# Gated cross-attention, then a top-2 mixture of expert feed-forward layers

A Trainium2 kernel in raw Bass, and a series of changes to it. Each change is traced through the code, then its result is given.

The 4096 tokens are handled as 16 pairs of 128-row tiles. Setup turns the weights and places the keys and part of the values; the main phase then runs one instruction stream per engine, ordered by counting semaphores, where `ready` waits for `item * per + per` or a given part. The tensor engine shares four PSUM banks, `PROJ`, `TURN`, `NORM` and `ROUTE`, between scores, projections, transposes and router work, and waits for their readers before reusing them. Each row is normalised, given its top-2 experts, and scattered into that expert's region of the DRAM buffer `routed`. A plan computed on the vector engine then gives each tile of 256 routed rows its expert and first row, and the expert results are added into `out`.

## The inputs

The reference program's inputs, by name, type and shape:

~~~text
x: float32 [4, 1024, 256]
ctx_1024: float32 [4, 77, 256]
g_xattn: float32 [1]
g_ffn: float32 [1]
L0_xattn_Wq: float32 [256, 256]
L0_xattn_bq: float32 [256]
L0_xattn_Wk: float32 [256, 256]
L0_xattn_bk: float32 [256]
L0_xattn_Wv: float32 [256, 256]
L0_xattn_bv: float32 [256]
L0_xattn_Wo: float32 [256, 256]
L0_xattn_bo: float32 [256]
L0_ffn_w_router: float32 [256, 8]
L0_ffn_w1: float32 [8, 256, 1024]
L0_ffn_b1: float32 [8, 1024]
L0_ffn_w2: float32 [8, 1024, 256]
L0_ffn_b2: float32 [8, 256]
~~~

## The kernel

This version passes the check below. Parts that the changes do not touch are left out, as marked.

~~~python
from contextlib import ExitStack
import concourse.bass as bass
from concourse import mybir
F32 = mybir.dt.float32
F16 = mybir.dt.float16
BF16 = mybir.dt.bfloat16
I32 = mybir.dt.int32
U32 = mybir.dt.uint32
ALU = mybir.AluOpType
ACT = mybir.ActivationFunctionType
AX = mybir.AxisListType
P = 128
BATCH, SEQ, D = 4, 1024, 256
KEYS = 77
HEADS = 16
DH = D // HEADS
E = 8
HID = 1024
TOKENS = BATCH * SEQ
LN_EPS = 1e-5
KC = D // P
HC = HID // P
PAIR = 2 * P
PAIRS = TOKENS // PAIR
PAIRS_PER_BATCH = SEQ // PAIR
TILES = TOKENS // P
BAND = 2 * DH
BANDS = P // BAND
SCORES = HEADS * KEYS
QUAD = 4 * KEYS
PCH = -(-SCORES // P)
VW = DH + 1
CHUNK_GROUPS = ((0, 4), (4, 4), (8, PCH - 8))
FACTOR_OPS = (3, 4)
ROWS_HELD = 3
POOL_PIECES = 4
EARLY_PIECES = 13
LATE_PIECES = 17
VCOLS = 3 * VW
SLOTS = 256
SB = SLOTS // P
MAX_TILES = TOKENS * 2 // SLOTS + E - 1
EARLY_TILES = 4
EARLY_PAIRS = 10
LATE_TILES = MAX_TILES - EARLY_TILES
assert EARLY_PAIRS * 4 * 128 > (EARLY_TILES - 1) * SLOTS + E * (SLOTS - 1)
FULL_TILES = MAX_TILES - 2 * (E - 1)
RUNS = 2 * E
REGION = TOKENS + SLOTS
ROUTED = E * REGION + SLOTS
ROW = D + E + 1
W_SCALE = 64.0
ROUTER_SCALE = 1024.0
def chunk_heads(c):
    first = P * c // KEYS
    return first, min((P * c + P - 1) // KEYS, HEADS - 1) - first + 1
def chunk_rows(c):
    return min(P, SCORES - P * c)
def value_pieces():
# ... lines 60 to 68 left out
def values_with_ones(k):
    return k.prob[0:KEYS, 1, 0:BATCH * HEADS * VW].rearrange("k (b h w) -> k b h w", b=BATCH, h=HEADS)
# ... lines 71 to 75 left out
def values_placed(eng, k):
    eng.wait_ge(k.v_placed[0], 16 * (len(value_pieces()) - POOL_PIECES))
    eng.wait_ge(k.v_placed[1], 16 * POOL_PIECES)
def ready(eng, sem, item, per=1, part=None):
    value = item * per + (per if part is None else part)
    if isinstance(value, int) and value <= 0:
        return
    eng.wait_ge(sem, value)
def settled(eng, sem, item, per=1, part=None):
    ready(eng, sem, item, per, part)
    eng.nop(nofuse=True)
def exists(pair):
    return 0 <= pair < PAIRS
def follows(pair):
    return 0 < pair < PAIRS
def item(m, par, shift):
    return 2 * m + (par + shift), m + (par + shift) // 2, (par + shift) % 2
def token_tile(i):
    return 0 <= i < TILES
def pipeline(even, odd, first=-2):
    for j in range(first, PAIRS):
        even(j)
        odd(j)
def setup_phase(nc, t, k):
    banks = k.banks
    with ExitStack() as ctx:
        def sb(name, shape, dt=F32):
            return ctx.enter_context(nc.sbuf_tensor(name, shape, dt))
        def sem(name):
            return ctx.enter_context(nc.semaphore(name))
# ... lines 106 to 125 left out
        wt_done = sem("wt_done")
        wt_sb = sem("wt_sb")
        ctx_done, ctx_sb = sem("ctx_done"), sem("ctx_sb")
        bias_done, bias_sb = sem("bias_done"), sem("bias_sb")
        key_done, key_sb = sem("key_done"), sem("key_sb")
        v_done, v_sb = sem("v_done"), sem("v_sb")
        tanh_sb, router_hi = sem("tanh_sb"), sem("router_hi")
        spread, key_lo_sb = sem("spread"), sem("key_lo_sb")
        top_made, top_copied = sem("top_made"), sem("top_copied")
        n_bias = E * HC
        weights = ["Wk", "Wv", "Wq", "Wo"]
        turned = [wk_t, wv_t, k.wq_t, k.wo_t]
        def spread_keys(dve, half, out, c):
            for i in range(2):
                dve.tensor_scalar(out[:, :, c, i], half[:, c].rearrange("p (b k) -> p b k", k=KEYS),
                                  odd_head[:, i:i + 1], None, ALU.mult).then_inc(spread, 1)
        with nc.Block() as block:
            @block.sync
            def _(sp):
                sp.dma_start(ctx_raw[:], t["ctx_1024"].rearrange("b k d -> k b d")).then_inc(ld_ctx, 16)
                for i, w in enumerate(weights):
                    sp.dma_start(w_raw[:, i], t["L0_xattn_" + w].rearrange("(c p) i -> p c i", p=P)).then_inc(ld_w[i], 16)
                for j in range(2):
                    sp.dma_start(k.x_in[:, j], x_rows[j]).then_inc(k.x_in_ld[j], 16)
                sp.wait_ge(consts, 2)
                sp.wait_ge(v_sb, BATCH // 2)
                place_values(sp, k, value_pieces()[POOL_PIECES:EARLY_PIECES], k.v_placed[0])
            @block.scalar
            def _(act):
                act.dma_start(bias_rows[0:n_bias, :],
                              t["L0_ffn_b1"].rearrange("e (m p) -> (e m) p", p=P)).then_inc(ld_bias, 16)
                for i, b in enumerate(("bq", "bk")):
                    act.dma_start(bias_rows[n_bias + KC * i:n_bias + KC * (i + 1), :].rearrange(
                        "c (r q) -> c r q", q=BAND),
                        t["L0_xattn_" + b].rearrange("(r c q) -> c r q", c=KC, q=BAND)).then_inc(ld_bias, 16)
                act.dma_start(bias_rows[n_bias + KC * 2:n_bias + KC * 3, :],
                              t["L0_xattn_bv"].rearrange("(c p) -> c p", p=P)).then_inc(ld_bias, 16)
                act.wait_ge(ctx_done, 1)
                for c in range(KC):
                    act.activation(ctx_t[:, c], banks[:, c, 0:BATCH * KEYS], ACT.Copy).then_inc(ctx_sb, 1)
                act.wait_ge(bias_done, 1)
                act.activation(k.bias_t[:], banks[:, 2, 0:n_bias + 3 * KC], ACT.Copy).then_inc(bias_sb, 1)
                act.wait_ge(bias_sb, 1)
                for c in range(KC):
                    act.wait_ge(key_done, c + 1)
                    act.activation(key_hi[:, c], banks[:, c, 0:BATCH * KEYS], ACT.Identity,
                                   bias=k.bias_t[:, n_bias + KC + c:n_bias + KC + c + 1]).then_inc(key_sb, 1)
                act.wait_ge(ld_g, 32)
                act.activation(k.gates[:], g_b[:], ACT.Tanh).then_inc(tanh_sb, 1)
                act.wait_ge(ld_wr, 16)
                act.wait_ge(k.xt_ps, 1)
                act.activation(k.xn_t[:].rearrange("p c n -> p (c n)"), banks[:, 3], ACT.Copy).then_inc(k.xt_sb, 1)
                act.wait_ge(k.q_ps, 1)
                for c in range(KC):
                    act.activation(k.q_hi[:, 0, c], banks[:, 2, c * PAIR:(c + 1) * PAIR], ACT.Identity,
                                   bias=k.bias_t[:, n_bias + c:n_bias + c + 1]).then_inc(k.q_sb, 1)
            @block.gpsimd
            def _(pool):
# ... lines 184 to 231 left out
                for part in range(1, 3):
                    pool.dma_start(k.spread_top[part * HEADS:(part + 1) * HEADS], k.spread_top[0:HEADS])\
                        .then_inc(top_copied, 16)
                pool.wait_ge(consts, 2)
                pool.wait_ge(v_sb, BATCH // 2)
                place_values(pool, k, value_pieces()[0:POOL_PIECES], k.v_placed[1])
                pool.wait_ge(top_copied, 32)
            @block.vector
            def _(dve):
                dve.memset(k.v_rows, 0.0).then_inc(consts, 1)
                dve.memset(v_aug, 1.0).then_inc(consts, 1)
                dve.wait_ge(made, 9)
                dve.tensor_copy(k.expert_no[:], iota_i[:]).then_inc(consts, 1)
                dve.tensor_copy(k.tile_no[:], iota_j[:]).then_inc(consts, 1)
                dve.wait_ge(consts, 4)
                dve.tensor_scalar(k.region_of[:], k.expert_no[:], float(REGION), None, ALU.mult).then_inc(consts, 1)
                dve.tensor_reduce(odd_head[:], head_mask[:].rearrange("p (h i) -> p i h", i=2), AX.X, ALU.add)\
                    .then_inc(consts, 1)
                def copy_turned(i):
                    dve.wait_ge(wt_done, i + 1)
# ... lines 252 to 259 left out
                def key_low_half(c):
                    dve.wait_ge(key_sb, c + 1)
                    dve.scalar_tensor_tensor(key_lo[:, c], banks[:, c, 0:BATCH * KEYS],
                                             k.bias_t[:, n_bias + KC + c:n_bias + KC + c + 1], key_hi[:, c],
                                             ALU.add, ALU.subtract).then_inc(key_lo_sb, 1)
                for i in range(2):
                    copy_turned(i)
# ... lines 267 to 272 left out
                key_low_half(0)
                dve.wait_ge(consts, 6)
                spread_keys(dve, key_hi, k.keys_hi, 0)
                dve.wait_ge(k.factors1, 3)
                for tile in range(2):
                    dve.tensor_scalar(k.x_norm[:, tile], k.x_in[:, 0, tile], k.mv[:, 0, tile, 0:1],
                                      k.rstd[:, 0, tile, 0:1], ALU.subtract, ALU.mult).then_inc(k.norm1, 1)
                key_low_half(1)
                copy_turned(2)
# ... lines 282 to 290 left out
                for c in range(KC):
                    dve.scalar_tensor_tensor(k.q_lo[:, 0, c], banks[:, 2, c * PAIR:(c + 1) * PAIR],
                                             k.bias_t[:, n_bias + c:n_bias + c + 1], k.q_hi[:, 0, c],
                                             ALU.add, ALU.subtract).then_inc(k.q_lo_sb, 1)
                dve.wait_ge(tanh_sb, 1)
                dve.wait_ge(ld_bo, 16)
                dve.tensor_scalar(k.gated_bo[:], bo_b[:], k.gates[:, 0:1], None, ALU.mult).then_inc(consts, 1)
                dve.wait_ge(ld_wr, 16)
                dve.tensor_scalar(k.w_router_halves[:, :, 0], k.w_router[:], ROUTER_SCALE, None, ALU.mult)\
                    .then_inc(router_hi, 1)
                dve.wait_ge(router_hi, 1)
                dve.scalar_tensor_tensor(k.w_router_halves[:, :, 1], k.w_router[:], ROUTER_SCALE,
                                         k.w_router_halves[:, :, 0], ALU.mult, ALU.subtract).then_inc(consts, 1)
            @block.tensor
            def _(pe):
                pe.wait_ge(made, 4)
                pe.wait_ge(ld_ctx, 16)
                for c in range(KC):
                    for b in range(BATCH):
# ... lines 310 to 331 left out
                turn_weight(2)
                pe.wait_ge(k.norm1, 2)
                for c in range(KC):
                    for tile in range(2):
# ... lines 336 to 356 left out
LOOP_TILES = range(6, MAX_TILES - 3 - (MAX_TILES - 3) % 2)
FULL_TILES_LOADED = 7
assert EARLY_TILES <= FULL_TILES_LOADED <= min(FULL_TILES, LOOP_TILES.start + 2)
def tile_exists(tile):
    return not isinstance(tile, int) or 0 <= tile < MAX_TILES
def tile_pipeline(eng, step, first):
    for s in range(first, LOOP_TILES.start):
        step(s // 2, s % 2)
    with eng.Fori(LOOP_TILES.start // 2, LOOP_TILES.stop // 2) as m:
        for par in range(2):
            step(m, par)
    for s in range(LOOP_TILES.stop, MAX_TILES + 2):
        step(s // 2, s % 2)
def main_phase(nc, t, k, out, routed):
    S, T, V = k.banks[:, 0:4], k.banks[:, 4:7], k.banks[:, 7]
    PROJ, TURN, NORM, ROUTE = (S[:, i] for i in range(4))
    MAX_T = T[:, 2, PAIR:PAIR + P // 2].bitcast(BF16)
    n_bias = E * HC
    HALF_LAYER = KC * HID // 2
    NT = LATE_TILES + 1
    HID_BANKS = 4
    PER = HC // HID_BANKS
    H = k.banks[:, 4:8]
    X_T = NORM
    Y = [PROJ, TURN]
    x_rows = t["x"].rearrange("b s d -> (b s) d").rearrange("(j t p) d -> j p t d", t=2, p=P)
    out_rows = out[0:TOKENS, :].rearrange("(j t p) d -> j p t d", t=2, p=P)
    with ExitStack() as ctx:
        def sb(name, shape, dt=F32):
            return ctx.enter_context(nc.sbuf_tensor(name, shape, dt))
        def sem(name):
            return ctx.enter_context(nc.semaphore(name))
        x_in, prob, row, pos, scat, x_in_ld = k.x_in, k.prob, k.row, k.pos, k.scat, k.x_in_ld
        q_hi, q_lo, x_norm, xn_t = k.q_hi, k.q_lo, k.x_norm, k.xn_t
        stats, mv, var_eps, rstd, neg_mean = k.stats, k.mv, k.var_eps, k.rstd, k.neg_mean
        top, top_t = k.top, k.top_t
        x_res = sb("x_res", [P, 2, 2, D])
        attn_t = sb("attn_t", [P, KC, PAIR])
        x2_hi, x2_lo = (sb(n, [P, KC, PAIR], F16) for n in ("x2_hi", "x2_lo"))
        x2_lo_sb = sem("x2_lo_sb")
        prob_t = sb("prob_t", [P, PCH, P])
        attn = sb("attn", [P, 2, D])
        stage = sb("stage", [P, 2, HALF_LAYER])
        den = sb("den", [P, 2, HEADS])
        offset = sb("offset", [P, 2, 1])
        logits = sb("logits", [P, 2, E])
# ... lines 403 to 454 left out
        ROUTER_OPS = 12
        PLACE_OPS = 5
        count_ps, plan_consts, plan, early_plan = (sem(n) for n in ("count_ps", "plan_consts", "plan", "early_plan"))
        PLAN_OPS = 21
        EARLY_OPS = 15
# ... lines 460 to 471 left out
        def halves(j):
            return [w[:, j // 2] for w in ((k.w1_hi, k.w1_lo), (k.w2_hi, k.w2_lo))[j % 2]]
        with nc.Block() as block:
# ... lines 475 to 498 left out
                def load_tile(j, pj):
                    ready(sp, xt_done, j - 2)
                    ready(sp, meta_sb, j - 2)
                    load_rows(sp, k, routed, j, pj)
# ... lines 503 to 538 left out
            def _(pool):
# ... lines 540 to 566 left out
                def odd(j):
                    if exists(j - 4):
                        scatter_rows(j - 4)
# ... lines 570 to 591 left out
                def step(m, par):
                    j, mj, pj = item(m, par, -2)
                    if tile_exists(j):
# ... lines 595 to 598 left out
                        for b in range(SB):
                            settled(pool, y_sb, j, SB, b + 1)
                            pool.indirect_dma_start(
                                out[:, :], bass.IndirectOffsetOnAxis(ap=meta[:, pj, b, E:E + 1].bitcast(U32), axis=0),
                                y[:, pj, b], None, compute_op=ALU.add).then_inc(added[pj], 16)
                    j, mj, pj = item(m, par, 0)
                    if tile_exists(j):
# ... lines 606 to 620 left out
            def _(act):
# ... lines 622 to 628 left out
                def copy_top(i):
                    ready(act, top_ps, i)
                    ready(act, pt_ps, i - 1, 3)
                    act.activation(top_t[:], MAX_T, ACT.Copy).then_inc(top_t_sb, 1)
                def exponentials(i):
                    ready(act, av_ps, i - 1)
                    for g, (first, n) in enumerate(CHUNK_GROUPS):
                        ready(act, pt_ps, i, 3, g + 1)
                        act.activation(prob_t[:, first:first + n, :].rearrange("p c n -> p (c n)"), T[:, g, 0:n * P],
                                       ACT.Exp, scale=DH ** -0.5).then_inc(pt_sb, 1)
                def copy_normalised(j):
                    ready(act, xt_ps, j)
                    ready(act, q_ps, j - 1)
                    act.activation(xn_t[:].rearrange("p c n -> p (c n)"), NORM, ACT.Copy).then_inc(xt_sb, 1)
                def high_half(j, half):
                    hi, lo = (w.rearrange("p c n -> p (c n)") for w in halves(j))
                    ready(act, stage_ld[half], j, 16)
                    act.activation(hi[:, half * HALF_LAYER:(half + 1) * HALF_LAYER], stage[:, half], ACT.Copy,
                                   scale=W_SCALE).then_inc(w_hi, 1)
                def normalise_row(j):
                    ready(act, factors2, j, FACTOR_OPS[1])
                    held = j % ROWS_HELD
                    ready(act, scat[held], j // ROWS_HELD - 1, 64)
                    for tile in range(2):
                        act.activation(row[:, held, tile, 0:D], x_res[:, j % 2, tile], ACT.Identity,
                                       scale=rstd[:, 1, tile, 0:1], bias=offset[:, tile, 0:1]).then_inc(norm2, 1)
                def route_exp(j):
                    ready(act, router, j, ROUTER_OPS, 4)
                    act.activation(l_exp[:], l_shift[:], ACT.Exp, scale=1.0 / ROUTER_SCALE).then_inc(router_exp, 1)
                def copy_attention(j):
                    ready(act, ot_ps, j)
                    ready(act, wo_ps, j - 1)
                    for c in range(KC):
                        act.activation(attn_t[:, c], TURN[:, c * PAIR:(c + 1) * PAIR], ACT.Identity,
                                       bias=k.bias_t[:, n_bias + 2 * KC + c:n_bias + 2 * KC + c + 1])\
                            .then_inc(ot_sb, 1)
                def copy_rows(j):
                    ready(act, x2t_ps, j)
                    ready(act, logit_ps, j - 1)
                    act.activation(x2_hi[:].rearrange("p c n -> p (c n)"), TURN, ACT.Copy).then_inc(x2t_sb, 1)
                def gelu(j, e, q):
                    ready(act, hid_ps, j, HID_BANKS, q + 1)
                    ready(act, h_lo_sb, j - 1, HID_BANKS, q + 1)
                    for c in range(q * PER, (q + 1) * PER):
                        ins = act.activation(hid[:, c], H[:, q, c % PER * SLOTS:(c % PER + 1) * SLOTS],
                                             ACT.Gelu_apprx_tanh, bias=k.bias_t[:, bass.ds(e * HC + c, 1)],
                                             scale=1.0 / W_SCALE)
                    ins.then_inc(hid_sb, 1)
                def high_rows(j):
                    ready(act, xt_done, j)
                    ready(act, hid_ps, j - 1, HID_BANKS)
                    ready(act, x_lo_sb, j - 1)
                    act.activation(x_hi.rearrange("p c n -> p (c n)"), X_T, ACT.Copy).then_inc(x_hi_sb, 1)
                def step(m, par):
                    j, mj, pj = item(m, par, 0)
# ... lines 684 to 755 left out
            def _(dve):
                top_halves = top[:].rearrange("p i n -> p (i n)").bitcast(BF16).rearrange(
                    "p (i a h b) -> p i a h b", i=2, h=HEADS, b=2)
                def top_part(i, a):
                    return top[:, i % 2, a * HEADS:(a + 1) * HEADS]
# ... lines 761 to 765 left out
                def split_top(i, a):
                    ready(dve, top_sb, i, 3, a)
                    dve.tensor_tensor(top_part(i, a), top_part(i, a - 1), top_halves[:, i % 2, a - 1, :, 1],
                                      ALU.subtract).then_inc(top_sb, 1)
                values = V[:, 0:HEADS * VW].rearrange("p (h w) -> p h w", w=VW)
                def inverse_sums(i):
                    ready(dve, av_ps, i)
                    dve.reciprocal(den[:, i % 2], values[:, :, DH]).then_inc(den_sb, 1)
                def normalise_attn(i):
                    ready(dve, den_sb, i)
                    ready(dve, ot_ps, i // 2 - 1)
                    dve.tensor_tensor(attn[:, i % 2].rearrange("p (h d) -> p h d", d=DH), values[:, :, 0:DH],
                                      den[:, i % 2].unsqueeze(2).to_broadcast([P, HEADS, DH]), ALU.mult)\
                        .then_inc(attn_sb, 1)
                def statistics(n, stat, x, j, tile):
                    if tile == 0:
                        ready(dve, stat, j - 1, 4)
                    dve.bn_stats(stats[:, n, tile], x[:, tile]).then_inc(stat, 1)
                def aggregate(n, stat, factors, j):
                    ready(dve, factors, j - 1, FACTOR_OPS[n])
                    settled(dve, stat, j, 4, 2)
                    for tile in range(2):
                        dve.bn_aggr(mv[:, n, tile], stats[:, n, tile]).then_inc(stat, 1)
                def low_half(j, half):
                    hi, lo = (w.rearrange("p c n -> p (c n)") for w in halves(j))
                    cols = slice(half * HALF_LAYER, (half + 1) * HALF_LAYER)
                    ready(dve, w_hi, j, 2, half + 1)
                    dve.scalar_tensor_tensor(lo[:, cols], stage[:, half], W_SCALE, hi[:, cols],
                                             ALU.mult, ALU.subtract).then_inc(w_lo, 1)
                def route(j, part, wait=None):
                    if part == 1:
                        ready(dve, logit_ps, j)
                    if part == 10:
                        ready(dve, router_exp, j)
                    if wait:
                        (settled if part in (2, 5) else ready)(dve, router, j, ROUTER_OPS, wait)
                    if part == 1:
                        dve.tensor_copy(logits[:].rearrange("p t e -> p (t e)"), ROUTE[:, 0:2 * E]).then_inc(router, 1)
                    if part == 2:
                        for tile in range(2):
                            dve.max(best[:, tile], logits[:, tile]).then_inc(router, 1)
                    if part == 4:
                        dve.tensor_tensor(l_shift[:], best[:], best[:, :, 0:1].to_broadcast([P, 2, E]), ALU.subtract)\
                            .then_inc(router, 1)
                    if part == 5:
                        for tile in range(2):
                            dve.max_index(best_i[:, tile], best[:, tile], logits[:, tile]).then_inc(router, 1)
                    if part == 7:
                        dve.tensor_copy(best_f[:], best_i[:, :, 0:2]).then_inc(router, 1)
                    if part == 8:
                        ready(dve, row_sb, j - 1, 3)
                        dve.tensor_tensor(mask[:], k.expert_no[:].unsqueeze(1).unsqueeze(1).to_broadcast([P, 2, 2, E]),
                                          best_f[:].unsqueeze(3).to_broadcast([P, 2, 2, E]), ALU.is_equal)\
                            .then_inc(router, 1)
                    if part == 9:
                        dve.tensor_tensor(chosen[:], mask[:, :, 0], mask[:, :, 1], ALU.add).then_inc(router, 1)
                    if part == 10:
                        dve.tensor_reduce(l_sum[:], l_exp[:], AX.X, ALU.add).then_inc(router, 1)
                    if part == 11:
                        dve.reciprocal(l_rec[:], l_sum[:]).then_inc(router, 1)
                    if part == 12:
                        dve.tensor_tensor(share[:], l_exp[:, :, 0:2], l_rec[:].unsqueeze(2).to_broadcast([P, 2, 2]),
                                          ALU.mult).then_inc(router, 1)
                def low_half_rows(j):
                    ready(dve, x2t_sb, j)
                    dve.tensor_tensor(x2_lo[:].rearrange("p c n -> p (c n)"), TURN,
                                      x2_hi[:].rearrange("p c n -> p (c n)"), ALU.subtract).then_inc(x2_lo_sb, 1)
                def add_attention(j):
                    x = x_res[:, j % 2]
                    ready(dve, wo_ps, j)
                    ready(dve, res_bo, j)
                    dve.scalar_tensor_tensor(x.rearrange("p t d -> p (t d)"), PROJ, k.gates[:, 0:1],
                                             x.rearrange("p t d -> p (t d)"), ALU.mult, ALU.add)\
                        .then_inc(x2_sb, 1)
                    ready(dve, x2_sb, j)
                    for tile in range(2):
                        statistics(1, stats2, x, j, tile)
                    aggregate(1, stats2, factors2, j)
                def place_rows(j):
# ... lines 845 to 850 left out
                    dve.tensor_tensor(placed[:], mask[:], place[:].unsqueeze(2).to_broadcast([P, 2, 2, E]),
                                      ALU.mult).then_inc(places, 1)
                    ready(dve, places, j, PLACE_OPS, 3)
                    with nc.allow_low_precision(reason="whole numbers below 2**24"):
                        dve.tensor_reduce(pos[:, j % ROWS_HELD], placed[:], AX.X, ALU.add).then_inc(places, 1)
                    dve.tensor_tensor(k.seen[:], k.seen[:], chosen[:, 1], ALU.add).then_inc(places, 1)
                def choose(j):
                    route(j, 2, 1)
                    route(j, 4, 3)
                    route(j, 5)
                    route(j, 7, 6)
                    route(j, 8, 7)
                    route(j, 9, 8)
                def shares(j):
                    route(j, 10)
                    route(j, 11, 10)
                    route(j, 12, 11)
                def planned(part):
                    dve.wait_ge(early_plan, part)
                def count_early():
                    dve.tensor_copy(count_i[:, 0], ROUTE[:, 2 * E:3 * E]).then_inc(early_plan, 1)
                def plan_early():
                    dve.wait_ge(xt_ps, PAIRS)
# ... lines 874 to 881 left out
                    dve.tensor_tensor(early_upto, upto[:, 0:E, 0:E], early_full[:].unsqueeze(1).to_broadcast([P, E, E]),
                                      ALU.mult).then_inc(early_plan, 1)
                    dve.tensor_scalar(early_skip[:], early_full[:], -float(SLOTS), float(REGION), ALU.mult, ALU.add)\
                        .then_inc(early_plan, 1)
# ... lines 886 to 888 left out
                    dve.tensor_tensor(early_past, k.tile_no[:, 0:EARLY_TILES].unsqueeze(2).to_broadcast([P, EARLY_TILES, E]),
                                      early_end[:].unsqueeze(1).to_broadcast([P, EARLY_TILES, E]), ALU.is_ge)\
                        .then_inc(early_plan, 1)
                    dve.tensor_scalar(early_until[:], early_end[:], float(EARLY_TILES), None, ALU.min).then_inc(early_plan, 1)
                    planned(8)
                    with nc.allow_low_precision(reason="whole numbers below 2**24"):
# ... lines 895 to 907 left out
                def split_hidden(j, pj, q):
                    part = slice(q * PER, (q + 1) * PER)
                    ready(dve, hid_sb, j, HID_BANKS, q + 1)
                    ready(dve, y_ps, j - 2)
                    dve.tensor_copy(h_hi[:, pj, part], hid[:, part]).then_inc(h_hi_sb, 1)
                    ready(dve, h_hi_sb, j, HID_BANKS, q + 1)
                    dve.tensor_tensor(h_lo[:, pj, part], hid[:, part], h_hi[:, pj, part], ALU.subtract)\
                        .then_inc(h_lo_sb, 1)
                def low_rows(j):
                    ready(dve, x_hi_sb, j)
                    dve.tensor_tensor(x_lo.rearrange("p c n -> p (c n)"), X_T,
                                      x_hi.rearrange("p c n -> p (c n)"), ALU.subtract).then_inc(x_lo_sb, 1)
                def finish_rows(j, mj, pj):
# ... lines 921 to 926 left out
                    for b in range(SB):
# ... lines 928 to 931 left out
                        dve.tensor_scalar(y[:, pj, b], y[:, pj, b],
                                          meta[:, pj, b, bass.ds(e, 1)], k.gates[:, 1:2],
                                          ALU.mult, ALU.mult).then_inc(y_sb, 1)
                def step(m, par):
                    j, mj, pj = item(m, par, 0)
# ... lines 937 to 945 left out
                def even(j):
# ... lines 947 to 962 left out
                    if follows(j + 1):
                        ready(dve, q_sb, j + 1, KC)
                        for c in range(KC):
                            dve.scalar_tensor_tensor(q_lo[:, (j + 1) % 2, c], PROJ[:, c * PAIR:(c + 1) * PAIR],
                                                     k.bias_t[:, n_bias + c:n_bias + c + 1], q_hi[:, (j + 1) % 2, c],
                                                     ALU.add, ALU.subtract).then_inc(q_lo_sb, 1)
                    if token_tile(i - 2):
                        inverse_sums(i - 2)
# ... lines 971 to 977 left out
                def odd(j):
# ... lines 979 to 989 left out
                    if token_tile(i - 2):
                        inverse_sums(i - 2)
                    if exists(j):
                        split_top(i, 2)
                    if token_tile(i - 2):
                        normalise_attn(i - 2)
                    if exists(j - 3):
                        low_half_rows(j - 3)
                    if exists(j):
                        low_half(j, 0)
                    if exists(j - 2):
                        add_attention(j - 2)
                    if exists(j - 3):
                        route(j - 3, 1)
# ... lines 1004 to 1010 left out
                split_hidden(0, 0, 0)
                place_rows(PAIRS - 3)
                shares(PAIRS - 3)
                split_hidden(0, 0, 1)
                add_attention(PAIRS - 1)
                low_rows(1)
                low_half_rows(PAIRS - 2)
                route(PAIRS - 2, 1)
                choose(PAIRS - 2)
                split_hidden(0, 0, 2)
                place_rows(PAIRS - 2)
                shares(PAIRS - 2)
                split_hidden(0, 0, 3)
                split_hidden(1, 1, 0)
                low_half_rows(PAIRS - 1)
                route(PAIRS - 1, 1)
                choose(PAIRS - 1)
                split_hidden(1, 1, 1)
                place_rows(PAIRS - 1)
                shares(PAIRS - 1)
                split_hidden(1, 1, 2)
                split_hidden(1, 1, 3)
                low_rows(2)
                def done(part):
                    dve.wait_ge(plan, part)
                dve.wait_ge(norm1, 2 * PAIRS)
                dve.scalar_tensor_tensor(run_base[:, 0:E], early[:], float(SLOTS), k.region_of[:], ALU.mult, ALU.add)\
                    .then_inc(plan_consts, 1)
                dve.wait_ge(plan_consts, 1)
                dve.tensor_scalar(packed_row[:], k.tile_no[:, 0:NT], float(SLOTS), run_base[:, 0:1], ALU.mult, ALU.add)\
                    .then_inc(plan_consts, 1)
                dve.memset(run_base[:, RUNS:RUNS + 1], float(E * REGION)).then_inc(plan_consts, 1)
                dve.wait_ge(count_ps, 1)
                dve.tensor_tensor(k.pad_at[:], ROUTE[:, 0:E], k.region_of[:], ALU.add).then_inc(plan, 1)
                dve.tensor_copy(count_i[:, 0], ROUTE[:, 0:E]).then_inc(plan, 1)
                dve.tensor_scalar(count_i[:, 1], ROUTE[:, 0:E], float(SLOTS - 1), None, ALU.add).then_inc(plan, 1)
                done(3)
                dve.tensor_scalar(tiles_i[:], count_i[:], SLOTS.bit_length() - 1, None, ALU.logical_shift_right)\
# ... lines 1049 to 1051 left out
                done(5)
                dve.wait_ge(plan_consts, 3)
                dve.tensor_tensor(run_length[:, 1], run_length[:, 1], run_length[:, 0], ALU.subtract).then_inc(plan, 1)
                dve.scalar_tensor_tensor(run_base[:, E:RUNS], run_length[:, 0], float(SLOTS), k.region_of[:],
                                         ALU.mult, ALU.add).then_inc(plan, 1)
                done(7)
                dve.tensor_tensor(run_length[:, 0], run_length[:, 0], early[:], ALU.subtract).then_inc(plan, 1)
                dve.tensor_tensor(jump[:], run_base[:, 1:RUNS + 1], run_base[:, 0:RUNS], ALU.subtract)\
                    .then_inc(plan, 1)
                done(8)
                dve.tensor_tensor(upto_runs, upto, lengths.unsqueeze(1).to_broadcast([P, RUNS, RUNS]), ALU.mult)\
                    .then_inc(plan, 1)
                done(10)
                dve.tensor_reduce(run_end[:], upto_runs, AX.X, ALU.add).then_inc(plan, 1)
                dve.scalar_tensor_tensor(skip[:], lengths, -float(SLOTS), jump[:], ALU.mult, ALU.add)\
                    .then_inc(plan, 1)
                done(11)
                dve.tensor_tensor(past, k.tile_no[:, 0:NT].unsqueeze(2).to_broadcast([P, NT, RUNS]),
                                  run_end[:].unsqueeze(1).to_broadcast([P, NT, RUNS]), ALU.is_ge).then_inc(plan, 1)
                done(13)
                dve.tensor_reduce(run_of[:], past, AX.X, ALU.add).then_inc(plan, 1)
                done(14)
                dve.tensor_tensor(past, past, skip[:].unsqueeze(1).to_broadcast([P, NT, RUNS]), ALU.mult)\
                    .then_inc(plan, 1)
                dve.tensor_scalar(late[:], run_of[:], float(E), -float(E), ALU.is_ge, ALU.mult).then_inc(plan, 1)
                done(15)
                dve.tensor_reduce(skipped[:], past, AX.X, ALU.add).then_inc(plan, 1)
                done(16)
                dve.tensor_tensor(expert_f[:], run_of[:], late[:], ALU.add).then_inc(plan, 1)
                done(17)
                dve.tensor_tensor(row_f[:], packed_row[:], skipped[:], ALU.add).then_inc(plan, 1)
                done(18)
                dve.tensor_scalar(k.expert_of[:, EARLY_TILES:EARLY_TILES + NT], expert_f[:], float(E - 1), None, ALU.min)\
# ... lines 1085 to 1091 left out
            def _(pe):
                def score_banks_free(i):
# ... lines 1094 to 1098 left out
                        ready(pe, q_lo_sb, min(j + 1, PAIRS - 1), KC)
                        ready(pe, ot_sb, min(j - 2, PAIRS - 1), KC)
                        ready(pe, places, j - 4, PLACE_OPS, 1)
                        if j - 4 == EARLY_PAIRS:
                            ready(pe, early_plan, 0)
                    else:
                        ready(pe, x2_lo_sb, j - 3)
                        ready(pe, x2_sb, min(j - 2, PAIRS - 1))
                        ready(pe, xt_sb, min(j + 2, PAIRS - 1))
                        ready(pe, router, j - 3, ROUTER_OPS, 1)
                def scores(i):
                    j, tile = i // 2, i % 2
                    b = j // PAIRS_PER_BATCH
# ... lines 1112 to 1153 left out
                def turn_pair(dst, src, done):
                    for c in range(KC):
                        for tile in range(2):
                            mm = pe.transpose(dst[:, c * PAIR + tile * P:c * PAIR + (tile + 1) * P],
                                              src[:, tile, c * P:(c + 1) * P], k.ident[:])
                    mm.then_inc(done, 1)
                def turn_normalised(j):
                    ready(pe, norm1, j, 2)
                    ready(pe, xt_sb, j - 1)
                    turn_pair(NORM, x_norm, xt_ps)
                def turn_attention(j):
                    ready(pe, attn_sb, j, 2)
                    ready(pe, x2_lo_sb, j - 2)
                    turn_pair(TURN, attn, ot_ps)
                def project_attention(j):
                    ready(pe, ot_sb, j, KC)
                    ready(pe, x2_sb, j - 1)
                    for tile in range(2):
                        for c in range(KC):
                            mm = pe.matmul(PROJ[:, tile * D:(tile + 1) * D], attn_t[:, c, tile * P:(tile + 1) * P],
                                           k.wo_t[:, c], start=(c == 0), stop=(c == KC - 1))
                    mm.then_inc(wo_ps, 1)
                def turn_rows(j):
                    ready(pe, norm2, j, 2)
                    ready(pe, ot_sb, min(j + 1, PAIRS - 1), KC)
                    turn_pair(TURN, row[:, j % ROWS_HELD, :, 0:D], x2t_ps)
                def router_logits(j):
                    ready(pe, x2_lo_sb, j)
                    ready(pe, places, j - 1, PLACE_OPS, 1)
                    for tile in range(2):
                        for c in range(KC):
                            for n, (half, w) in enumerate(((x2_hi, 0), (x2_hi, 1), (x2_lo, 0))):
                                mm = pe.matmul(ROUTE[:, tile * E:(tile + 1) * E], half[:, c, tile * P:(tile + 1) * P],
                                               k.w_router_halves[:, c, w], start=(c == 0 and n == 0),
                                               stop=(c == KC - 1 and n == 2))
                    mm.then_inc(logit_ps, 1)
                def ranks(j):
                    ready(pe, router, j, ROUTER_OPS, 9)
                    ready(pe, places, j - 1, PLACE_OPS)
                    if j == EARLY_PAIRS:
                        pe.matmul(ROUTE[:, 2 * E:3 * E], k.ones[:], k.seen[:], start=True, stop=True)
                    pe.matmul(ROUTE[:, 0:E], k.before[:], chosen[:, 0], start=True, stop=False)
                    pe.matmul(ROUTE[:, 0:E], k.ones[:], k.seen[:], start=False, stop=True)
                    pe.matmul(ROUTE[:, E:2 * E], k.before[:], chosen[:, 1], start=True, stop=False)
                    pe.matmul(ROUTE[:, E:2 * E], k.ones[:], k.seen[:], start=False, stop=False)
                    pe.matmul(ROUTE[:, E:2 * E], k.ones[:], chosen[:, 0], start=False, stop=True)\
                        .then_inc(rank_ps, 1)
# ... lines 1201 to 1221 left out
                def second_layer(j, e, pj, b):
                    ready(pe, h_lo_sb, j, HID_BANKS)
                    ready(pe, y_bias, j - 2, SB)
                    n = 0
                    for c in range(HC):
                        for h, w in ((h_hi, k.w2_hi), (h_hi, k.w2_lo), (h_lo, k.w2_hi)):
                            mm = pe.matmul(Y[pj][:, b * D:(b + 1) * D], h[:, pj, c, b * P:(b + 1) * P],
                                           w[:, bass.ds(e, 1), c, :].rearrange("p a n -> p (a n)"),
                                           start=(n == 0), stop=(n == 3 * HC - 1))
                            n += 1
                    if b == SB - 1:
                        mm.then_inc(y_ps, 1)
# ... lines 1234 to 1317 left out
                pe.wait_ge(x2_sb, PAIRS)
                second_layer(0, first, 0, 0)
                ranks(PAIRS - 1)
                second_layer(0, first, 0, 1)
                pe.wait_ge(places, PLACE_OPS * PAIRS)
                pe.matmul(ROUTE[:, 0:E], k.ones[:], k.seen[:], start=True, stop=True).then_inc(count_ps, 1)
                pe.wait_ge(x2_lo_sb, PAIRS)
                tile_pipeline(pe, step, 2)
class Kept:
    pass
def load_rows(sp, k, routed, tile, par):
    at = sp.value_load(k.row_of[0:1, bass.ds(tile, 1)], min_val=0, max_val=E * REGION)
    sp.dma_start(k.x_row[:, par], routed[bass.ds(at, SLOTS), :].rearrange("(t p) r -> p t r", p=P))\
        .then_inc(k.row_ld[par], 16)
def gated_cross_attention_and_experts(nc, t, out):
    k = Kept()
    with ExitStack() as ctx:
        def sb(name, shape, dt=F32):
            return ctx.enter_context(nc.sbuf_tensor(name, shape, dt))
        k.banks = ctx.enter_context(nc.psum_tensor("banks", [P, 8, 512], F32))
# ... lines 1338 to 1355 left out
        k.row_ld = [ctx.enter_context(nc.semaphore(f"row_ld{i}")) for i in range(2)]
        k.pads = ctx.enter_context(nc.semaphore("pads"))
        k.scat = [ctx.enter_context(nc.semaphore(f"scat{i}")) for i in range(ROWS_HELD)]
        k.x_in_ld = [ctx.enter_context(nc.semaphore(f"x_in_ld{i}")) for i in range(2)]
        k.v_placed = [ctx.enter_context(nc.semaphore(f"v_placed{i}")) for i in range(2)]
        routed = nc.dram_tensor("routed", [ROUTED, ROW], F32, kind="Internal").ap()
        with ExitStack() as attn_ctx:
            def sba(name, shape, dt=F32):
                return attn_ctx.enter_context(nc.sbuf_tensor(name, shape, dt))
# ... lines 1365 to 1375 left out
            k.top = sba("top", [P, 2, P])
            k.top_t = sba("top_t", [P, P], BF16)
            k.spread_top = sba("spread_top", [P, PCH * P], BF16)
            k.v_area = sba("v_area", [P, HC * SLOTS])
            k.v_rows = k.v_area[:, 0:BATCH * PCH * VCOLS].rearrange("p (b c n) -> p b c n", b=BATCH, c=PCH)
            k.w_router = sba("w_router", [P, KC, E])
            k.w_router_halves = sba("w_router_halves", [P, KC, 2, E], F16)
            k.gated_bo = sba("gated_bo", [P, D])
            k.token_no = sba("token_no", [P, TOKENS // P], I32)
            k.x_in = sba("x_in", [P, 2, 2, D])
            k.prob = sba("prob", [P, 2, PCH * P])
            k.minus_half = sba("minus_half", [P, 1])
            k.x_norm = sba("x_norm", [P, 2, D])
# ... lines 1389 to 1394 left out
            k.stats1, k.factors1, k.norm1, k.xt_ps, k.xt_sb, k.q_ps, k.q_sb, k.q_lo_sb = (
                attn_ctx.enter_context(nc.semaphore(n))
# ... lines 1397 to 1399 left out
_INS = ["x", "ctx_1024", "g_xattn", "g_ffn", "L0_xattn_Wq", "L0_xattn_bq", "L0_xattn_Wk", "L0_xattn_bk",
        "L0_xattn_Wv", "L0_xattn_bv", "L0_xattn_Wo", "L0_xattn_bo", "L0_ffn_w_router", "L0_ffn_w1", "L0_ffn_b1",
        "L0_ffn_w2", "L0_ffn_b2"]
def kernel(**inputs):
# ... lines 1404 to 1409 left out
    for name in _INS:
        a = _np.ascontiguousarray(inputs[name])
        arrays[f"in_{name}_dram"] = a
        args[name] = nc.dram_tensor(f"in_{name}_dram", a.shape, _mybir.dt.from_np(a.dtype), kind="ExternalInput").ap()
    out = nc.dram_tensor("out_0_dram", (TOKENS + SLOTS, D), F32, kind="ExternalOutput").ap()
# ... lines 1415 to 1418 left out
~~~

## The check

Each version is built for the chip and then run in the instruction-level simulator with its race detector on. The run must end, and the outputs must be finite and agree with the reference within bounds. A version can fail by a data race (a PSUM bank conflict among them), a semaphore race, a deadlock, NaN or inf, wrong values, a read of memory that it has not written, or a refusal by the build. The simulator fills memory that was never written with NaN and refuses most reads of bytes that still belong to an earlier tile.

## Change 1, to the kernel above

This one passes the check and is taken as given; a later change starts from it.

~~~diff
--- before.py
+++ after.py
@@ -1102,7 +1102,7 @@
                         if j - 4 == EARLY_PAIRS:
                             ready(pe, early_plan, 0)
                     else:
-                        ready(pe, x2_lo_sb, j - 3)
+                        ready(pe, x2t_sb, j - 3)
                         ready(pe, x2_sb, min(j - 2, PAIRS - 1))
                         ready(pe, xt_sb, min(j + 2, PAIRS - 1))
                         ready(pe, router, j - 3, ROUTER_OPS, 1)
@@ -1163,7 +1163,7 @@
                     turn_pair(NORM, x_norm, xt_ps)
                 def turn_attention(j):
                     ready(pe, attn_sb, j, 2)
-                    ready(pe, x2_lo_sb, j - 2)
+                    ready(pe, x2t_sb, j - 2)
                     turn_pair(TURN, attn, ot_ps)
                 def project_attention(j):
                     ready(pe, ot_sb, j, KC)
~~~

## Change 2, on top of change 1

~~~diff
--- before.py
+++ after.py
@@ -50,7 +50,6 @@
 ROUTED = E * REGION + SLOTS
 ROW = D + E + 1
 W_SCALE = 64.0
-ROUTER_SCALE = 1024.0
 def chunk_heads(c):
     first = P * c // KEYS
     return first, min((P * c + P - 1) // KEYS, HEADS - 1) - first + 1
@@ -129,7 +128,7 @@
         bias_done, bias_sb = sem("bias_done"), sem("bias_sb")
         key_done, key_sb = sem("key_done"), sem("key_sb")
         v_done, v_sb = sem("v_done"), sem("v_sb")
-        tanh_sb, router_hi = sem("tanh_sb"), sem("router_hi")
+        tanh_sb = sem("tanh_sb")
         spread, key_lo_sb = sem("spread"), sem("key_lo_sb")
         top_made, top_copied = sem("top_made"), sem("top_copied")
         n_bias = E * HC
@@ -295,12 +294,6 @@
                 dve.wait_ge(tanh_sb, 1)
                 dve.wait_ge(ld_bo, 16)
                 dve.tensor_scalar(k.gated_bo[:], bo_b[:], k.gates[:, 0:1], None, ALU.mult).then_inc(consts, 1)
-                dve.wait_ge(ld_wr, 16)
-                dve.tensor_scalar(k.w_router_halves[:, :, 0], k.w_router[:], ROUTER_SCALE, None, ALU.mult)\
-                    .then_inc(router_hi, 1)
-                dve.wait_ge(router_hi, 1)
-                dve.scalar_tensor_tensor(k.w_router_halves[:, :, 1], k.w_router[:], ROUTER_SCALE,
-                                         k.w_router_halves[:, :, 0], ALU.mult, ALU.subtract).then_inc(consts, 1)
             @block.tensor
             def _(pe):
                 pe.wait_ge(made, 4)
@@ -392,8 +385,7 @@
         top, top_t = k.top, k.top_t
         x_res = sb("x_res", [P, 2, 2, D])
         attn_t = sb("attn_t", [P, KC, PAIR])
-        x2_hi, x2_lo = (sb(n, [P, KC, PAIR], F16) for n in ("x2_hi", "x2_lo"))
-        x2_lo_sb = sem("x2_lo_sb")
+        x2_t = sb("x2_t", [P, KC, PAIR])
         prob_t = sb("prob_t", [P, PCH, P])
         attn = sb("attn", [P, 2, D])
         stage = sb("stage", [P, 2, HALF_LAYER])
@@ -654,7 +646,7 @@
                                        scale=rstd[:, 1, tile, 0:1], bias=offset[:, tile, 0:1]).then_inc(norm2, 1)
                 def route_exp(j):
                     ready(act, router, j, ROUTER_OPS, 4)
-                    act.activation(l_exp[:], l_shift[:], ACT.Exp, scale=1.0 / ROUTER_SCALE).then_inc(router_exp, 1)
+                    act.activation(l_exp[:], l_shift[:], ACT.Exp).then_inc(router_exp, 1)
                 def copy_attention(j):
                     ready(act, ot_ps, j)
                     ready(act, wo_ps, j - 1)
@@ -665,7 +657,7 @@
                 def copy_rows(j):
                     ready(act, x2t_ps, j)
                     ready(act, logit_ps, j - 1)
-                    act.activation(x2_hi[:].rearrange("p c n -> p (c n)"), TURN, ACT.Copy).then_inc(x2t_sb, 1)
+                    act.activation(x2_t[:].rearrange("p c n -> p (c n)"), TURN, ACT.Copy).then_inc(x2t_sb, 1)
                 def gelu(j, e, q):
                     ready(act, hid_ps, j, HID_BANKS, q + 1)
                     ready(act, h_lo_sb, j - 1, HID_BANKS, q + 1)
@@ -826,10 +818,6 @@
                     if part == 12:
                         dve.tensor_tensor(share[:], l_exp[:, :, 0:2], l_rec[:].unsqueeze(2).to_broadcast([P, 2, 2]),
                                           ALU.mult).then_inc(router, 1)
-                def low_half_rows(j):
-                    ready(dve, x2t_sb, j)
-                    dve.tensor_tensor(x2_lo[:].rearrange("p c n -> p (c n)"), TURN,
-                                      x2_hi[:].rearrange("p c n -> p (c n)"), ALU.subtract).then_inc(x2_lo_sb, 1)
                 def add_attention(j):
                     x = x_res[:, j % 2]
                     ready(dve, wo_ps, j)
@@ -993,8 +981,6 @@
                         split_top(i, 2)
                     if token_tile(i - 2):
                         normalise_attn(i - 2)
-                    if exists(j - 3):
-                        low_half_rows(j - 3)
                     if exists(j):
                         low_half(j, 0)
                     if exists(j - 2):
@@ -1014,7 +1000,6 @@
                 split_hidden(0, 0, 1)
                 add_attention(PAIRS - 1)
                 low_rows(1)
-                low_half_rows(PAIRS - 2)
                 route(PAIRS - 2, 1)
                 choose(PAIRS - 2)
                 split_hidden(0, 0, 2)
@@ -1022,7 +1007,6 @@
                 shares(PAIRS - 2)
                 split_hidden(0, 0, 3)
                 split_hidden(1, 1, 0)
-                low_half_rows(PAIRS - 1)
                 route(PAIRS - 1, 1)
                 choose(PAIRS - 1)
                 split_hidden(1, 1, 1)
@@ -1178,14 +1162,12 @@
                     ready(pe, ot_sb, min(j + 1, PAIRS - 1), KC)
                     turn_pair(TURN, row[:, j % ROWS_HELD, :, 0:D], x2t_ps)
                 def router_logits(j):
-                    ready(pe, x2_lo_sb, j)
+                    ready(pe, x2t_sb, j)
                     ready(pe, places, j - 1, PLACE_OPS, 1)
                     for tile in range(2):
                         for c in range(KC):
-                            for n, (half, w) in enumerate(((x2_hi, 0), (x2_hi, 1), (x2_lo, 0))):
-                                mm = pe.matmul(ROUTE[:, tile * E:(tile + 1) * E], half[:, c, tile * P:(tile + 1) * P],
-                                               k.w_router_halves[:, c, w], start=(c == 0 and n == 0),
-                                               stop=(c == KC - 1 and n == 2))
+                            mm = pe.matmul(ROUTE[:, tile * E:(tile + 1) * E], x2_t[:, c, tile * P:(tile + 1) * P],
+                                           k.w_router[:, c], start=(c == 0), stop=(c == KC - 1))
                     mm.then_inc(logit_ps, 1)
                 def ranks(j):
                     ready(pe, router, j, ROUTER_OPS, 9)
@@ -1321,7 +1303,7 @@
                 second_layer(0, first, 0, 1)
                 pe.wait_ge(places, PLACE_OPS * PAIRS)
                 pe.matmul(ROUTE[:, 0:E], k.ones[:], k.seen[:], start=True, stop=True).then_inc(count_ps, 1)
-                pe.wait_ge(x2_lo_sb, PAIRS)
+                pe.wait_ge(x2t_sb, PAIRS)
                 tile_pipeline(pe, step, 2)
 class Kept:
     pass
@@ -1379,7 +1361,6 @@
             k.v_area = sba("v_area", [P, HC * SLOTS])
             k.v_rows = k.v_area[:, 0:BATCH * PCH * VCOLS].rearrange("p (b c n) -> p b c n", b=BATCH, c=PCH)
             k.w_router = sba("w_router", [P, KC, E])
-            k.w_router_halves = sba("w_router_halves", [P, KC, 2, E], F16)
             k.gated_bo = sba("gated_bo", [P, D])
             k.token_no = sba("token_no", [P, TOKENS // P], I32)
             k.x_in = sba("x_in", [P, 2, 2, D])
~~~

The change computes the router logits from one fp32 copy x2_t and k.w_router, dropping the fp16 halves, low_half_rows, x2_lo_sb and ROUTER_SCALE. Two things are to be checked: whether the waits now on x2t_sb cover the last read of TURN and the write of x2_t, and whether the logits from router_logits and the exponential in route_exp use the same scale.

`copy_rows(j)` reads `TURN` into `x2_t` and raises `x2t_sb` when it ends; the second read, by `low_half_rows`, is gone. `turn_attention(j)` waits for count j - 1, so the copy of pair j - 2 has ended. The bank check waits for count j - 2, the copy of pair j - 3. `pe.wait_ge(x2t_sb, PAIRS)` asks for all 16 before `tile_pipeline` uses `TURN` as `Y[1]`.

`router_logits(j)` waits for count j + 1, so `x2_t` is written. The next write waits for `logit_ps`, raised by the previous pair's last matmul; the Trainium skill's TensorE page says matmuls complete in program order, so all reads are over. `k.w_router` has landed too: `act.wait_ge(ld_wr, 16)` stands ahead of every `copy_rows` on the scalar queue.

Each tile sums KC = 2 fp32 products into `ROUTE[:, tile * E:(tile + 1) * E]`; the two slices are the 16 columns that `route` copies. Neither operand carries the factor 1024, and `route_exp` applies `ACT.Exp` to `l_shift` without its inverse. Logits and exponential share scale 1.

Verdict: it passes the check.

Result: the version passed the check.

## Change 3, on top of change 2

~~~diff
--- before.py
+++ after.py
@@ -1017,11 +1017,8 @@
                 low_rows(2)
                 def done(part):
                     dve.wait_ge(plan, part)
-                dve.wait_ge(norm1, 2 * PAIRS)
+                dve.tensor_scalar(packed_row[:], k.tile_no[:, 0:NT], float(SLOTS), None, ALU.mult).then_inc(plan_consts, 1)
                 dve.scalar_tensor_tensor(run_base[:, 0:E], early[:], float(SLOTS), k.region_of[:], ALU.mult, ALU.add)\
-                    .then_inc(plan_consts, 1)
-                dve.wait_ge(plan_consts, 1)
-                dve.tensor_scalar(packed_row[:], k.tile_no[:, 0:NT], float(SLOTS), run_base[:, 0:1], ALU.mult, ALU.add)\
                     .then_inc(plan_consts, 1)
                 dve.memset(run_base[:, RUNS:RUNS + 1], float(E * REGION)).then_inc(plan_consts, 1)
                 dve.wait_ge(count_ps, 1)
~~~

The change removes the vector engine's wait on norm1 before the plan and computes packed_row from k.tile_no alone, without adding run_base[:, 0:1]. Two things are to be checked: whether the plan's writes stay ordered after every access that the norm1 wait protected, and whether row_f, the sum of packed_row and skipped, still gives each late tile's first row in routed.

`turn_normalised(15)` waits for `norm1` at 32. Above the plan, the vector engine runs `route(PAIRS - 1, 1)`, which waits for `logit_ps` at 16. Those logits come from the attention of pair 15, hence from its normalised rows, so the plan still follows that work. `plan_consts` still gets three increments for its wait of 3.

`jump` is the difference of neighbouring `run_base` entries, and `skip` takes off 256 per tile. Summed over the runs passed, `skipped` gives run r the amount `run_base[r] - run_base[0]`, less 256 per earlier tile. The starting term, `early[0] * 256` with expert 0's region at 0, was in `packed_row` and is missing.

`early_until` clips running totals at 4. Ten pairs make 5120 choices, 640 per expert when even, so experts 0 and 1 give two early tiles each. Expert 2's first late tile belongs at 2 * 4352 = 8704 and gets 8192, row 3840 of expert 1's region, far above its roughly 1024 rows. `load_rows` fetches 256 rows of `routed` never written, all NaN. Expert 0's late tiles also repeat rows, but those are finite.

Verdict: it produces NaN or inf.

Result: the version produced NaN or inf.

~~~text
NonfiniteError: routed has 67840 nan elements, 100%
~~~

## Change 4, to the kernel above

~~~diff
--- before.py
+++ after.py
@@ -1182,10 +1182,12 @@
                     ready(pe, places, j - 1, PLACE_OPS, 1)
                     for tile in range(2):
                         for c in range(KC):
-                            for n, (half, w) in enumerate(((x2_hi, 0), (x2_hi, 1), (x2_lo, 0))):
-                                mm = pe.matmul(ROUTE[:, tile * E:(tile + 1) * E], half[:, c, tile * P:(tile + 1) * P],
-                                               k.w_router_halves[:, c, w], start=(c == 0 and n == 0),
-                                               stop=(c == KC - 1 and n == 2))
+                            pe.matmul(ROUTE[:, 2 * tile * E:2 * (tile + 1) * E], x2_hi[:, c, tile * P:(tile + 1) * P],
+                                      k.w_router_halves[:, c].rearrange("p a e -> p (a e)"), start=(c == 0), stop=False,
+                                      skip_group_check=True)
+                            mm = pe.matmul(ROUTE[:, 2 * tile * E:(2 * tile + 1) * E], x2_lo[:, c, tile * P:(tile + 1) * P],
+                                           k.w_router_halves[:, c, 0], start=False, stop=(c == KC - 1),
+                                           skip_group_check=True)
                     mm.then_inc(logit_ps, 1)
                 def ranks(j):
                     ready(pe, router, j, ROUTER_OPS, 9)
~~~

The change has router_logits multiply x2_hi by both halves of k.w_router_halves in one matmul, giving each tile 2 * E columns of ROUTE, and add the x2_lo product to the first E. Two things are to be checked: whether ROUTE[:, 2 * E:4 * E] is free when router_logits writes it, and whether the columns that route copies into logits hold each tile's complete sum.

`ROUTE` is one bank of 512 fp32 columns and E is 8, so tile 1 now uses columns 16 to 31. `ranks` writes columns 16 to 23 when `j == EARLY_PAIRS`; `count_early` copies them with the first increment of `early_plan`, and the bank check waits for that increment with `ready(pe, early_plan, 0)`. The sums have room in the bank, and what decides is which columns are read.

For tile 0, columns 0 to 7 gather `x2_hi` and `x2_lo` times the high half of the weights, and columns 8 to 15 gather `x2_hi` times the low half. Tile 1 has the same in 16 to 23 and 24 to 31. Part 1 of `route` still copies `ROUTE[:, 0:2 * E]` into `logits`, shaped [P, 2, E].

So `logits[:, 0]` lacks its low-half product, and `logits[:, 1]` holds tile 0's low-half products with nothing of tile 1. `dve.max` and `dve.max_index` choose experts, and the values that the shares come from, out of those remainders for 128 of every 256 tokens. `logit_ps` is still raised once per pair, so the kernel ends, with finite but wrong outputs.

Verdict: it gives wrong values.

Result: the version gave wrong values.

~~~text
output 0 (4, 1024, 256): relative error 2.308e-01 (under 2e-2 is asked for); farthest at (3, 944, 203): 0.8088647723197937 for 3.0902366638183594
~~~
